# A change to a kernel

A Trainium2 kernel in raw Bass. Each change is traced through the code before it is run; then its result is given, and at the end why.

## The inputs

The reference program's inputs, by name, type and shape:

~~~text
x: float32 [16, 256, 32, 32]
L0_conv_Wp: float32 [768, 256]
L0_conv_bp: float32 [768]
L0_conv_Wo: float32 [256, 256]
L0_conv_bo: float32 [256]
L1_conv_norm_w: float32 [256]
L1_conv_norm_b: float32 [256]
L1_conv_qkv_w: float32 [768, 256]
L1_conv_proj_w: float32 [256, 256]
L1_conv_proj_b: float32 [256]
~~~

## The kernel

This version passes the check below. Parts that the changes do not touch are left out, as marked.

~~~python
import numpy as np
import concourse.bass as bass
import concourse.mybir as mybir
from contextlib import ExitStack
F32 = mybir.dt.float32
F32R = mybir.dt.float32r
ALU = mybir.AluOpType
ACT = mybir.ActivationFunctionType
AX = mybir.AxisListType
P = 128
B, C, HW = 16, 256, 32 * 32
HEADS, D = 4, 64
CC = C // P
JT = HW // P
HALF = 512
IT = HALF // P
GROUPS = 8
GSIZE = C // GROUPS
EPS = 1e-5
Q_SCALE = D ** -0.5
L1_SCALE = C ** -0.5
LEAD = 5
LAG = 2
POOL_NORM = (0,)
PRO, BODY, LAST = "prologue", "body", "last"
LOOPS = B - 1
def heads(*hs):
    return [("H", h, c) for h in hs for c in range(2)]
L1_UNITS = [("L", 0, 0), ("L", 0, 1)]
NEXT_TILES = [(("H", 2, 0), it) for it in range(IT)] + [(("H", 2, 1), 0)]
def tiles_of(units, gen):
    return [(u, it, gen) for u in units for it in range(IT)]
def make_slots(kind):
    if kind == PRO:
        lead_in, units, gap = 17, heads(0, 1), None
        fill = {0: "w0", 1: "w1", 2: "w2", 3: "w3", 4: "w4", 5: "w5",
                6: "Q0", 7: "K0", 8: "Va", 9: "Vb", 10: "Q1", 11: "K1"}
        do = {2: ["x0"], 4: ["x1"], 13: ["VS"]}
    elif kind == BODY:
        lead_in, units, gap = 0, heads(2, 3, 0, 1) + L1_UNITS, None
        fill = {5: "Q0", 6: "K0", 10: "Va", 11: "Vb", 12: "Q1", 13: "K1", 19: "W0", 20: "W1",
                22: "G1", 23: "G2", 25: "g0", 26: "g1", 28: "va", 29: "vb"}
        do = {0: ["x0"], 3: ["x1"], 8: ["O0"], 18: ["VS", "O1"], 21: ["s0"], 22: ["s1"],
              24: ["h0"], 25: ["h1"]}
    else:
        lead_in, units, gap = 0, heads(2, 3) + L1_UNITS, (16, 15)
        fill = {19: "W0", 20: "W1", 22: "G1", 23: "G2", 24: "g0", 25: "g1", 26: "va", 27: "vb"}
        do = {8: ["O0"], 18: ["O1"], 20: ["s0"], 21: ["s1"], 24: ["h0", "h1"]}
    real = tiles_of(units, 0)
    order = [None] * lead_in + real
    if gap:
        order = order[:gap[0]] + [None] * gap[1] + order[gap[0]:]
    following = [] if kind == LAST else [(u, it, 1) for u, it in NEXT_TILES]
    slots = []
    for s, t in enumerate(order):
        a = s + LEAD
        ahead = order[a] if a < len(order) else (following[a - len(order)] if a - len(order) < len(following) else None)
        slots.append(dict(tile=t, score=ahead, fill=fill.get(s), do=do.get(s, [])))
    return slots
SLOTS = {k: make_slots(k) for k in (PRO, BODY, LAST)}
def value_slots(slots, s):
    out = [s - LAG] if s >= LAG and slots[s - LAG]["tile"] else []
    if s == len(slots) - 1:
        out += [k for k in range(s - LAG + 1, s + 1) if slots[k]["tile"]]
    return out
def finished(slots, s):
    return [slots[k]["tile"][0] for k in value_slots(slots, s) if slots[k]["tile"][1] == IT - 1]
def ring_order(kind):
    out = []
    for sl in SLOTS[kind]:
        out += [sl["score"]] if sl["score"] else []
        out += [sl["fill"]] if sl["fill"] else []
    return out
def softmax_order(kind):
    out = [] if kind == PRO else [(*NEXT_TILES[-1], 0)]
    for sl in SLOTS[kind][:-1]:
        out += [sl["score"]] if sl["score"] else []
    return out
def per_slot(kind, of):
    return [x for s in range(len(SLOTS[kind])) for x in of(SLOTS[kind], s)]
def jts(slots, k):
    u, it, _ = slots[k]["tile"]
    return [(u, 2 * it), (u, 2 * it + 1)]
def order_of(pick):
    return {k: pick(k) for k in (PRO, BODY, LAST)}
def done_fills(kind, skip=()):
    return [sl["fill"] for sl in SLOTS[kind] if sl["fill"] and sl["fill"] not in skip]
def tasks(kind, names):
    return [d for sl in SLOTS[kind] for d in sl["do"] if d in names]
NO_HI = ("W0", "W1", "G1", "G2")
ORDER = {
    "ring_full": order_of(ring_order),
    "t_full": order_of(lambda k: per_slot(k, lambda sl, s: jts(sl, s) if sl[s]["tile"] else [])),
    "pv_done": order_of(lambda k: per_slot(k, lambda sl, s: [j for v in value_slots(sl, s) for j in jts(sl, v)])),
    "max_done": order_of(softmax_order),
    "exp_done": order_of(softmax_order),
    "rden_done": order_of(softmax_order),
    "norm_act": order_of(lambda k: [t for t in softmax_order(k) if t[1] not in POOL_NORM]),
    "norm_pool": order_of(lambda k: [t for t in softmax_order(k) if t[1] in POOL_NORM]),
    "hi_done": order_of(lambda k: done_fills(k, NO_HI)),
    "lo_done": order_of(done_fills),
    "acc_lower": order_of(lambda k: [u for u in per_slot(k, finished) if u[0] == "H"]),
    "acc_done": order_of(lambda k: per_slot(k, finished)),
    "split_hi": order_of(lambda k: tasks(k, ("x0", "x1", "VS", "O0", "O1", "h0", "h1"))),
    "split_lo": order_of(lambda k: tasks(k, ("x0", "x1", "O0", "O1", "h0", "h1"))),
    "v3_lo": order_of(lambda k: tasks(k, ("VS",))),
    "h_done": order_of(lambda k: tasks(k, ("h0", "h1"))),
    "stats_done": order_of(lambda k: tasks(k, ("s0", "s1"))),
    "dev_done": order_of(lambda k: ["dev"] if k != PRO else []),
    "rstd_done": order_of(lambda k: ["rstd"] if k != PRO else []),
}
assert len(ORDER["ring_full"][BODY]) % 2 == 0
class At:
    def __init__(self, kind, n):
        self.kind, self.n = kind, n
    def base(self, name):
        o = ORDER[name]
        if self.kind == PRO:
            return 0
        if self.kind == BODY:
            return self.n * len(o[BODY]) + len(o[PRO])
        return LOOPS * len(o[BODY]) + len(o[PRO])
    def back(self, name, key):
        before = [BODY] if self.kind == LAST else [PRO, BODY]
# ... lines 125 to 127 left out
    def of(self, name, key, previous=False):
        if previous:
            return self.base(name) - self.back(name, key)
        return self.base(name) + ORDER[name][self.kind].index(key) + 1
    def of_tile(self, name, tile):
        if tile in ORDER[name][self.kind]:
            return self.of(name, tile)
        return self.of(name, (tile[0], tile[1], 1), previous=True)
# ... lines 136 to 138 left out
def build_program(nc, x, Wp, bp, Wo, bo, norm_w, norm_b, qkv_w, proj_w, proj_b, out):
# ... lines 140 to 142 left out
    with ctx:
        def sb(name, shape, dt=F32):
            return ctx.enter_context(nc.sbuf_tensor(name, shape, dt))
        def sem(name):
            return ctx.enter_context(nc.semaphore(name))
        x_stage = sb("x_stage", [P, HW])
        resid = sb("resid", [P, CC, HW])
# ... lines 150 to 156 left out
        pt_hi = sb("pt_hi", [P, 4, HALF], F32R)
        pt_lo = sb("pt_lo", [P, 4, HALF], F32R)
        o_f = sb("o_f", [P, CC, HW])
# ... lines 160 to 171 left out
        bias0 = sb("bias0", [P, 3, CC])
        vecs = sb("vecs", [P, 4, CC])
# ... lines 174 to 195 left out
        ring = [ctx.enter_context(nc.psum_tensor(f"ring{i}", [P, HW], F32)) for i in range(2)]
        tbank = [ctx.enter_context(nc.psum_tensor(f"tbank{i}", [P, HALF], F32)) for i in range(2)]
        acc = [ctx.enter_context(nc.psum_tensor(f"acc{i}", [P, HALF], F32)) for i in range(2)]
        S = {name: sem(name) for name in ORDER}
        ring_full, t_full, pv_done = S["ring_full"], S["t_full"], S["pv_done"]
        max_done, exp_done, rden_done = S["max_done"], S["exp_done"], S["rden_done"]
        norm_act, norm_pool = S["norm_act"], S["norm_pool"]
        hi_done, lo_done, acc_lower, acc_done = S["hi_done"], S["lo_done"], S["acc_lower"], S["acc_done"]
        split_hi, split_lo, v3_lo, h_done = S["split_hi"], S["split_lo"], S["v3_lo"], S["h_done"]
        stats_done, dev_done, rstd_done = S["stats_done"], S["dev_done"], S["rstd_done"]
        thi_done, tlo_done = sem("thi_done"), sem("tlo_done")
# ... lines 207 to 211 left out
        CHAIN = 5
        block = ctx.enter_context(nc.Block())
        def buf(unit, it):
            return unit[2] * IT + it
        def image_passes(kind, n):
            return 0 if kind == PRO else n if kind == BODY else LOOPS
# ... lines 218 to 220 left out
        def projections(kind, n):
            return 1 if kind == PRO else n + 2
        def sp_part(sp, kind, n):
# ... lines 224 to 250 left out
            if kind == BODY:
                sp.wait_ge(split_lo, at.base("split_lo"))
                load_x(n + 1, 0)
            if kind != LAST:
                sp.wait_ge(split_lo, at.of("split_lo", "x0"))
                load_x(0 if kind == PRO else n + 1, 1)
                duplicate_k(0)
# ... lines 258 to 260 left out
            if kind != PRO:
                image = n if kind == BODY else B - 1
                for u in L1_UNITS:
                    sp.wait_ge(acc_done, at.of("acc_done", u))
                    cols = slice(u[2] * HALF, u[2] * HALF + HALF)
                    for cc in range(CC):
                        sp.dma_start(out_t[image, cc, :, cols], resid[:, cc, cols]).then_inc(stored, 16)
            if kind == LAST:
                sp.wait_ge(stored, B * 4 * 16)
            else:
                if kind == BODY:
                    sp.wait_ge(stored, (n + 1) * 4 * 16)
                for cc in range(CC):
                    sp.dma_start(resid[:, cc, :], x_t[0 if kind == PRO else n + 1, cc]).then_inc(resid_loaded, 16)
        def pe_part(pe, kind, n):
            at = At(kind, n)
# ... lines 277 to 283 left out
            def take_ring(key):
# ... lines 285 to 293 left out
                elif previous and old[:2] == NEXT_TILES[-1]:
                    pe.wait_ge(exp_done, at.of("exp_done", (*old[:2], 0)))
                else:
                    pe.wait_ge(exp_done, at.of("exp_done", old, previous))
                return ring[at.ring_buffer(key)]
            def scores(tile):
                (layer, h, c), it, gen = tile
                dst = take_ring(tile)
                q = slice((c * IT + it) * P, (c * IT + it + 1) * P)
                if layer == "H":
                    if c == 0 and it == 0 and h % 2 == 0:
                        pe.wait_ge(lo_done, at.of("lo_done", f"K{h // 2}"))
                        pe.wait_ge(k_dup[h // 2], projections(kind, n) * 4 * 16)
                    for j in range(2):
                        keys = slice(j * HALF, (j + 1) * HALF)
                        last = products(dst[:, keys], [(q_st[:, h, q], k_hh[:, h, keys]),
                                                       (q_st[:, h, q], k_ll[:, h, keys])])
                else:
                    if c == 0 and it == 0:
                        pe.wait_ge(lo_done, at.of("lo_done", "g1"))
                    for j in range(2):
                        keys = slice(j * HALF, (j + 1) * HALF)
                        last = products(dst[:, keys], [
                            (l[:, cc, q], r[:, cc, keys]) for cc in range(CC)
                            for l, r in ((og_hi, chan_hi), (og_hi, chan_lo), (og_lo, chan_hi))])
                last.then_inc(ring_full, 1)
# ... lines 320 to 326 left out
            def by_token(dst, half, w_hi, w_lo):
# ... lines 328 to 332 left out
                return last
            def filler(name):
                dst = take_ring(name)
                if name in ("w0", "w1"):
                    if name == "w0":
                        pe.wait_ge(w_loaded, 15 * 16)
                        pe.wait_ge(const_made, 5)
                    cc = int(name[1])
                    for t in range(6):
                        last = nc.tensor.transpose(dst[:, t * P:(t + 1) * P], raw_wp[:, t, cc * P:(cc + 1) * P], ident[:, :])
                elif name in ("w2", "w3"):
                    raw = raw_wo if name == "w2" else raw_pj
                    for cc in range(CC):
                        for a in range(2):
                            last = nc.tensor.transpose(dst[:, cc * C + a * P:cc * C + (a + 1) * P],
                                                       raw[:, a, cc * P:(cc + 1) * P], ident[:, :])
                elif name == "w4":
                    for m in range(CC):
                        last = products(dst[:, m * C:(m + 1) * C], [
                            (raw_l1[:, a, m * P:(m + 1) * P], raw_l1[:, 2 + a, :]) for a in range(2)])
                elif name == "w5":
                    pe.wait_ge(lo_done, at.of("lo_done", "w3"))
                    for m in range(CC):
                        last = products(dst[:, m * C:(m + 1) * C], [
                            (raw_l1[:, 4 + a, m * P:(m + 1) * P], pj_t[:, a, :]) for a in range(2)])
                elif name[0] in "QK":
                    t, pair = "QK".index(name[0]), int(name[1])
                    pe.wait_ge(split_hi, at.of("split_hi", "x1"))
                    pe.wait_ge(split_lo, at.of("split_lo", "x1"))
                    cols = slice(pair * P, (pair + 1) * P)
                    last = by_channel(dst, [wp_hi[:, cc, t, cols] for cc in range(CC)],
                                      [wp_lo[:, cc, t, cols] for cc in range(CC)], chan_hi, chan_lo)
                elif name[0] == "V":
                    last = by_token(dst, "ab".index(name[1]), [wp_hi[:, cc, 2, :] for cc in range(CC)],
                                    [wp_lo[:, cc, 2, :] for cc in range(CC)])
                elif name[0] == "W":
                    pe.wait_ge(split_hi, at.of("split_hi", "O1"))
                    pe.wait_ge(split_lo, at.of("split_lo", "O1"))
                    cols = slice(int(name[1]) * P, (int(name[1]) + 1) * P)
                    last = by_channel(dst, [wo_hi[:, cc, cols] for cc in range(CC)],
                                      [wo_lo[:, cc, cols] for cc in range(CC)], og_hi, og_lo)
                elif name == "G1":
                    pe.wait_ge(stats_done, at.of("stats_done", "s1"))
                    last = products(dst[:, 0:CC], [(gmean[:, :], mv[:, :, 0])])
                elif name == "G2":
                    pe.wait_ge(dev_done, at.of("dev_done", "dev"))
                    last = products(dst[:, 0:CC], [(gmean[:, :], spread[:, :])])
                elif name[0] == "g":
                    pe.wait_ge(split_hi, at.of("split_hi", "h1"))
                    pe.wait_ge(split_lo, at.of("split_lo", "h1"))
                    cols = slice(int(name[1]) * P, (int(name[1]) + 1) * P)
                    last = by_channel(dst, [a_hi[:, cc, cols] for cc in range(CC)],
                                      [a_lo[:, cc, cols] for cc in range(CC)], chan_hi, chan_lo)
                else:
                    last = by_token(dst, "ab".index(name[1]), [b_hi[:, cc, :] for cc in range(CC)],
                                    [b_lo[:, cc, :] for cc in range(CC)])
                last.then_inc(ring_full, 1)
            def transposes(s):
                u, it, _ = slots[s]["tile"]
                if it == 0:
                    pe.wait_ge(norm_act, at.of_tile("norm_act", (u, IT - 1, 0)))
                    pe.wait_ge(norm_pool, at.of_tile("norm_pool", (u, max(POOL_NORM), 0)))
                for u, jt in jts(slots, s):
                    i = ORDER["t_full"][kind].index((u, jt))
                    if i >= 2 or kind != PRO:
                        pe.wait_ge(tlo_done, at.base("t_full") + i - 1)
                    for q in range(IT):
                        last = nc.tensor.transpose(tbank[jt % 2][:, q * P:(q + 1) * P],
                                                   probs[:, buf(u, q), jt * P:(jt + 1) * P], ident[:, :])
                    last.then_inc(t_full, 1)
            def values(s):
                order = ORDER["acc_done"][kind]
                for u, jt in jts(slots, s):
                    i = ORDER["t_full"][kind].index((u, jt))
                    first, final = jt == 0, jt == JT - 1
                    if first:
                        k = order.index(u)
                        if u[0] == "L":
                            pe.wait_ge(acc_done, at.base("acc_done") + k)
                        elif kind != PRO and k < 2:
                            pe.wait_ge(acc_done, at.base("acc_done"))
                        elif k >= 2:
                            pe.wait_ge(acc_done, at.base("acc_done") + k - 1)
                        if u == ("H", 0, 0):
                            pe.wait_ge(lo_done, at.of("lo_done", "Vb"))
                        if u == ("H", 3, 0):
                            pe.wait_ge(v3_lo, at.base("v3_lo"))
                        if u == ("L", 0, 0):
                            pe.wait_ge(lo_done, at.of("lo_done", "vb"))
                    pe.wait_ge(thi_done, at.base("t_full") + i + 1)
                    hi, lo = pt_hi[:, jt % 4, :], pt_lo[:, jt % 4, :]
                    if u[0] == "H":
                        v = v_st[:, u[1], jt, :]
                        nc.tensor.matmul(acc[u[2]][:, :], v, hi, start=first, stop=False)
                        pe.wait_ge(tlo_done, at.base("t_full") + i + 1)
                        last = nc.tensor.matmul(acc[u[2]][:, :], v, lo, start=False, stop=final)
                    else:
                        for m in range(CC):
                            o = slice(m * P, (m + 1) * P)
                            products(acc[m][:, :], [(v1_hi[:, jt, o], hi), (v1_lo[:, jt, o], hi)],
                                     start=first, stop=False)
                        pe.wait_ge(tlo_done, at.base("t_full") + i + 1)
                        for m in range(CC):
                            o = slice(m * P, (m + 1) * P)
                            last = products(acc[m][:, :], [(v1_hi[:, jt, o], lo)], start=False, stop=final)
                    last.then_inc(pv_done, 1)
            for s, sl in enumerate(slots):
                todo = value_slots(slots, s)
                if todo[:1] == [s - LAG]:
                    values(s - LAG)
                if sl["tile"]:
                    transposes(s)
                rest = [v for v in todo if v != s - LAG]
                for v in rest[:-1]:
                    values(v)
                if sl["score"]:
                    scores(sl["score"])
                if sl["fill"]:
                    filler(sl["fill"])
                for v in rest[-1:]:
                    values(v)
        def act_part(act, kind, n):
            at = At(kind, n)
            slots = SLOTS[kind]
            def upper(dst, src, **kw):
                return nc.scalar.activation(dst, src, ACT.Identity, **kw)
            def exponent(tile):
                u, it, _ = tile
                act.wait_ge(max_done, at.of("max_done", tile))
                free_probs(act, at, tile)
                b = buf(u, it)
                nc.scalar.activation(probs[:, b, :], ring[ring_of(at, tile)][:, :], ACT.Exp, bias=negmax[:, b:b + 1],
                                     accum_out=den[:, b:b + 1]).then_inc(exp_done, 1)
            def normalise(tile):
                b = buf(*tile[:2])
                act.wait_ge(rden_done, at.of("rden_done", tile))
                nc.scalar.activation(probs[:, b, :], probs[:, b, :], ACT.Copy,
                                     scale=rden[:, b:b + 1]).then_inc(norm_act, 1)
            def fill_hi(name):
                src = ring[at.ring_buffer(name)]
                act.wait_ge(ring_full, at.of("ring_full", name))
                if name in ("w0", "w1"):
                    cc = int(name[1])
                    upper(wp_hi[:, cc, 0, :], src[:, 0:C], scale=Q_SCALE)
                    last = upper(wp_hi[:, cc, 1:3, :], src[:, C:3 * C].rearrange("p (t c) -> p t c", t=2))
                elif name == "w2":
                    last = upper(wo_hi[:, :, :], src[:, 0:2 * C].rearrange("p (t c) -> p t c", t=2))
                elif name == "w3":
                    last = upper(pj_t, src[:, 0:2 * C].rearrange("p (t c) -> p t c", t=2))
                elif name == "w4":
                    last = upper(a_hi[:, :, :], src[:, 0:2 * C].rearrange("p (t c) -> p t c", t=2), scale=L1_SCALE)
                elif name == "w5":
                    last = upper(b_hi[:, :, :], src[:, 0:2 * C].rearrange("p (t c) -> p t c", t=2))
                elif name[0] in "QK":
                    t, pair = "QK".index(name[0]), int(name[1])
                    dst = (q_st, k_hh)[t]
                    if kind == PRO:
                        if name == "Q0":
                            act.wait_ge(bias_scaled, 1)
                    else:
                        if pair == 0:
                            act.wait_ge(ring_full, at.base("ring_full") - ring_back(at, (("H", 1, 1), IT - 1, 0)))
                        else:
                            act.wait_ge(ring_full, at.of("ring_full", (("H", 3, 1), IT - 1, 0)))
                        if t == 1:
                            act.wait_ge(k_dup[pair], (projections(kind, n) - 1) * 4 * 16)
                    for hh in range(2):
                        rows = slice(D * hh, D * hh + D)
                        last = upper(dst[rows, 2 * pair + hh, :], src[rows, :], bias=bias0[rows, t, pair:pair + 1])
                elif name[0] == "V":
                    half = "ab".index(name[1])
                    if kind != PRO:
                        act.wait_ge(pv_done, at.of("pv_done", (("H", 2, 1), JT - 1)))
                    jt = slice(half * JT // 2, (half + 1) * JT // 2)
                    view = src[:, :].rearrange("p (j h d) -> p j h d", h=HEADS, d=D)
                    for h in range(HEADS - 1):
                        upper(v_st[:, h, jt, 0:D], view[:, :, h, :])
                    stage = x_stage[:, 0:JT * D].rearrange("p (j d) -> p j d", d=D)
                    if name == "Va":
                        act.wait_ge(split_lo, at.of("split_lo", "x1"))
                    last = nc.scalar.activation(stage[:, jt, :], view[:, :, HEADS - 1, :], ACT.Identity)
                elif name[0] == "g":
                    last = upper(og_hi[:, int(name[1]), :], src[:, :])
                else:
                    half = "ab".index(name[1])
                    last = upper(v1_hi[:, half * JT // 2:(half + 1) * JT // 2, :],
                                 src[:, :].rearrange("p (j c) -> p j c", c=C))
                last.then_inc(hi_done, 1)
            def task(name):
                if name in ("x0", "x1"):
                    cc = int(name[1])
                    if kind == BODY and cc == 0:
                        act.wait_ge(ring_full, at.base("ring_full") - ring_back(at, (("L", 0, 1), IT - 1, 0)))
                    act.wait_ge(x_loaded, x_loads(kind, n, cc))
                    upper(chan_hi[:, cc, :], x_stage[:, :]).then_inc(split_hi, 1)
                elif name == "VS":
                    if kind == BODY:
                        act.wait_ge(pv_done, at.of("pv_done", (("H", 3, 1), JT - 1)))
                    act.wait_ge(hi_done, at.of("hi_done", "Vb"))
                    upper(v_st[:, HEADS - 1, :, 0:D],
                          x_stage[:, 0:JT * D].rearrange("p (j d) -> p j d", d=D)).then_inc(split_hi, 1)
                elif name in ("O0", "O1"):
                    pair = int(name[1])
                    if pair == 0:
                        act.wait_ge(acc_done, at.base("acc_done") - acc_back(at, ("H", 1, 1)))
                    else:
                        act.wait_ge(acc_done, at.of("acc_done", ("H", 3, 1)))
                    if pair == 0 and kind != PRO:
                        act.wait_ge(ring_full, at.base("ring_full"))
                    upper(og_hi[:, pair, :], o_f[:, pair, :]).then_inc(split_hi, 1)
                elif name in ("h0", "h1"):
                    cc = int(name[1])
                    act.wait_ge(h_done, at.of("h_done", name))
                    if kind == BODY and cc == 0:
                        act.wait_ge(ring_full, at.of("ring_full", "K1"))
                    upper(chan_hi[:, cc, :], x_stage[:, :]).then_inc(split_hi, 1)
            if kind == PRO:
                act.wait_ge(vec_loaded, 10 * 16)
                nc.scalar.activation(bias0[:, 0, :], bias0[:, 0, :], ACT.Copy, scale=Q_SCALE).then_inc(bias_scaled, 1)
            for s, sl in enumerate(slots):
                tile = softmax_tile(kind, s)
                if tile:
                    exponent(tile)
                if sl["tile"]:
                    for u, jt in jts(slots, s):
                        i = ORDER["t_full"][kind].index((u, jt))
                        act.wait_ge(t_full, at.base("t_full") + i + 1)
                        if i >= 4 or kind != PRO:
                            act.wait_ge(pv_done, at.base("t_full") + i + 1 - 4)
                        upper(pt_hi[:, jt % 4, :], tbank[jt % 2][:, :]).then_inc(thi_done, 1)
                for u in finished(slots, s):
                    if u[0] == "H":
                        _, h, c = u
                        act.wait_ge(pv_done, at.of("pv_done", (u, JT - 1)))
                        if h == 0 and kind == BODY:
                            act.wait_ge(split_lo, at.of("split_lo", "O0"))
                        if h == 2 and c == 0:
                            act.wait_ge(split_lo, at.base("split_lo"))
                        nc.scalar.activation(o_f[D * (h % 2):D * (h % 2) + D, h // 2, c * HALF:(c + 1) * HALF],
                                             acc[c][D:2 * D, :], ACT.Identity).then_inc(acc_lower, 1)
                if tile and tile[1] not in POOL_NORM:
                    normalise(tile)
                if s > 0 and slots[s - 1]["fill"] and slots[s - 1]["fill"] not in NO_HI:
                    fill_hi(slots[s - 1]["fill"])
                for name in sl["do"]:
                    task(name)
        def dve_part(dve, kind, n):
            at = At(kind, n)
            slots = SLOTS[kind]
            links = [0]
            def link(instruction):
                links[0] += 1
                instruction.then_inc(chain, 1)
                dve.wait_ge(chain, image_passes(kind, n) * CHAIN + links[0])
            def lower(dst, src, hi, scale=None, bias=None):
                if scale is None and bias is None:
                    return nc.vector.tensor_tensor(dst, src, hi.bitcast(F32), ALU.subtract)
                if bias is None:
                    return nc.vector.scalar_tensor_tensor(dst, src, scale, hi.bitcast(F32), ALU.mult, ALU.subtract)
                return nc.vector.scalar_tensor_tensor(dst, src, bias, hi.bitcast(F32), ALU.add, ALU.subtract)
            def fill_lo(name):
                src = ring[at.ring_buffer(name)]
                if name in NO_HI:
                    dve.wait_ge(ring_full, at.of("ring_full", name))
                else:
                    dve.wait_ge(hi_done, at.of("hi_done", name))
                if name in ("w0", "w1"):
                    cc = int(name[1])
                    lower(wp_lo[:, cc, 0, :], src[:, 0:C], wp_hi[:, cc, 0, :], scale=Q_SCALE)
                    last = lower(wp_lo[:, cc, 1:3, :], src[:, C:3 * C].rearrange("p (t c) -> p t c", t=2),
                                 wp_hi[:, cc, 1:3, :])
                elif name == "w2":
                    last = lower(wo_lo[:, :, :], src[:, 0:2 * C].rearrange("p (t c) -> p t c", t=2), wo_hi[:, :, :])
                elif name == "w3":
                    last = nc.vector.memset(mhalf[:, :], -0.5)
                elif name == "w4":
                    last = lower(a_lo[:, :, :], src[:, 0:2 * C].rearrange("p (t c) -> p t c", t=2), a_hi[:, :, :],
                                 scale=L1_SCALE)
                elif name == "w5":
                    last = lower(b_lo[:, :, :], src[:, 0:2 * C].rearrange("p (t c) -> p t c", t=2), b_hi[:, :, :])
                elif name[0] == "Q":
                    pair = int(name[1])
                    for hh in range(2):
                        rows, other = slice(D * hh, D * hh + D), slice(D - D * hh, 2 * D - D * hh)
                        h = 2 * pair + hh
                        last = lower(q_st[other, h, :], src[rows, :], q_st[rows, h, :], bias=bias0[rows, 0, pair:pair + 1])
                elif name[0] == "K":
                    pair = int(name[1])
                    for hh in range(2):
                        rows, h = slice(D * hh, D * hh + D), 2 * pair + hh
                        last = lower(k_ll[rows, h, :], src[rows, :], k_hh[rows, h, :], bias=bias0[rows, 1, pair:pair + 1])
                elif name[0] == "V":
                    half = "ab".index(name[1])
                    jt = slice(half * JT // 2, (half + 1) * JT // 2)
                    view = src[:, :].rearrange("p (j h d) -> p j h d", h=HEADS, d=D)
                    for h in range(HEADS - 1):
                        last = lower(v_st[:, h, jt, D:2 * D], view[:, :, h, :], v_st[:, h, jt, 0:D])
                elif name[0] == "W":
                    m = int(name[1])
                    dve.wait_ge(resid_loaded, (image_passes(kind, n) + 1) * CC * 16)
                    last = nc.vector.scalar_tensor_tensor(resid[:, m, :], src[:, :], vecs[:, 0, m:m + 1],
                                                          resid[:, m, :], ALU.add, ALU.add)
                elif name == "G1":
                    last = nc.vector.tensor_copy(gm[:, :], src[:, 0:CC])
                elif name == "G2":
                    last = nc.vector.tensor_scalar(varp[:, :], src[:, 0:CC], EPS, None, ALU.add)
                elif name[0] == "g":
                    last = lower(og_lo[:, int(name[1]), :], src[:, :], og_hi[:, int(name[1]), :])
                else:
                    half = "ab".index(name[1])
                    jt = slice(half * JT // 2, (half + 1) * JT // 2)
                    last = lower(v1_lo[:, jt, :], src[:, :].rearrange("p (j c) -> p j c", c=C), v1_hi[:, jt, :])
                last.then_inc(lo_done, 1)
                if name == "G1":
                    dve.wait_ge(lo_done, at.of("lo_done", "G1"))
                    link(nc.vector.tensor_tensor(dev[:, :], mv[:, :, 0], gm[:, :], ALU.subtract))
                    link(nc.vector.tensor_tensor(dev2[:, :], dev[:, :], dev[:, :], ALU.mult))
                    nc.vector.tensor_tensor(spread[:, :], dev2[:, :], mv[:, :, 1], ALU.add).then_inc(dev_done, 1)
            def task(name):
                if name == "VS":
                    dve.wait_ge(split_hi, at.of("split_hi", "VS"))
                    stage = x_stage[:, 0:JT * D].rearrange("p (j d) -> p j d", d=D)
                    lower(v_st[:, HEADS - 1, :, D:2 * D], stage, v_st[:, HEADS - 1, :, 0:D]).then_inc(v3_lo, 1)
                elif name in ("s0", "s1"):
                    m = int(name[1])
                    dve.wait_ge(lo_done, at.of("lo_done", f"W{m}"))
                    nc.vector.bn_stats(bst[:, m, 0, :], resid[:, m, 0:HALF])
                    nc.vector.bn_stats(bst[:, m, 1, :], resid[:, m, HALF:HW])
                    dve.drain()
                    nc.vector.bn_aggr(mv[:, m, :], bst[:, m, :, :].rearrange("p a b -> p (a b)")).then_inc(stats_done, 1)
                elif name in ("h0", "h1"):
                    cc = int(name[1])
                    if cc == 0:
                        dve.wait_ge(rstd_done, at.of("rstd_done", "rstd"))
                        link(nc.vector.tensor_tensor(ga[:, :], rstd[:, :], vecs[:, 1, :], ALU.mult))
                        link(nc.vector.tensor_tensor(gam[:, :], gm[:, :], ga[:, :], ALU.mult))
                        link(nc.vector.tensor_tensor(gb[:, :], vecs[:, 2, :], gam[:, :], ALU.subtract))
                    else:
                        dve.wait_ge(split_lo, at.of("split_lo", "h0"))
                    nc.vector.tensor_scalar(x_stage[:, :], resid[:, cc, :], ga[:, cc:cc + 1], gb[:, cc:cc + 1],
                                            ALU.mult, ALU.add).then_inc(h_done, 1)
            if kind == PRO:
                dve.wait_ge(vec_loaded, 10 * 16)
            for s, sl in enumerate(slots):
                tile = softmax_tile(kind, s)
                if tile:
                    b = buf(*tile[:2])
                    dve.wait_ge(ring_full, ring_value(at, tile))
                    nc.vector.tensor_reduce(negmax[:, b:b + 1], ring[ring_of(at, tile)][:, :], axis=AX.X, op=ALU.max,
                                            negate=True).then_inc(max_done, 1)
                    dve.wait_ge(exp_done, at.of("exp_done", tile))
                    nc.vector.reciprocal(rden[:, b:b + 1], den[:, b:b + 1]).then_inc(rden_done, 1)
                if sl["tile"]:
                    for u, jt in jts(slots, s):
                        i = ORDER["t_full"][kind].index((u, jt))
                        dve.wait_ge(thi_done, at.base("t_full") + i + 1)
                        lower(pt_lo[:, jt % 4, :], tbank[jt % 2][:, :], pt_hi[:, jt % 4, :]).then_inc(tlo_done, 1)
                for u in finished(slots, s):
                    layer, h, c = u
                    cols = slice(c * HALF, (c + 1) * HALF)
                    if layer == "H":
                        dve.wait_ge(acc_lower, at.of("acc_lower", u))
                        rows = slice(D * (h % 2), D * (h % 2) + D)
                        o = o_f[rows, h // 2, cols]
                        nc.vector.scalar_tensor_tensor(o, acc[c][0:D, :], bias0[rows, 2, h // 2:h // 2 + 1], o,
                                                       ALU.add, ALU.add).then_inc(acc_done, 1)
                    else:
                        dve.wait_ge(pv_done, at.of("pv_done", (u, JT - 1)))
                        for m in range(CC):
                            last = nc.vector.scalar_tensor_tensor(resid[:, m, cols], acc[m][:, :], vecs[:, 3, m:m + 1],
                                                                  resid[:, m, cols], ALU.add, ALU.add)
                        last.then_inc(acc_done, 1)
                if s > 0 and slots[s - 1]["fill"]:
                    fill_lo(slots[s - 1]["fill"])
                for name in sl["do"]:
                    task(name)
        def pool_part(pool, kind, n):
            at = At(kind, n)
            slots = SLOTS[kind]
            if kind == PRO:
                pool.memset(ident[:, :], 0.0).then_inc(const_made, 1)
                pool.memset(gmean[:, :], 1.0 / GSIZE).then_inc(const_made, 1)
                pool.wait_ge(const_made, 2)
                pool.affine_select(out=ident[:, :], in_=ident[:, :], compare_op=ALU.not_equal, fill=1.0, base=0,
                                   pattern=[[-1, P]], channel_multiplier=1).then_inc(const_made, 1)
                g = gmean[:, :].rearrange("p (g c) -> p g c", c=GSIZE)
                pool.affine_select(out=g, in_=g, compare_op=ALU.is_ge, fill=0.0, base=0,
                                   pattern=[[-GSIZE, P // GSIZE], [0, GSIZE]], channel_multiplier=1).then_inc(const_made, 1)
                pool.wait_ge(const_made, 4)
                pool.affine_select(out=g, in_=g, compare_op=ALU.is_ge, fill=0.0, base=GSIZE - 1,
                                   pattern=[[GSIZE, P // GSIZE], [0, GSIZE]], channel_multiplier=-1).then_inc(const_made, 1)
            for s, sl in enumerate(slots):
                tile = softmax_tile(kind, s)
                if tile and tile[1] in POOL_NORM:
                    b = buf(*tile[:2])
                    pool.wait_ge(rden_done, at.of("rden_done", tile))
                    pool.tensor_tensor(probs[:, b, :], probs[:, b, :], rden[:, b:b + 1].to_broadcast([P, HW]), ALU.mult).then_inc(norm_pool, 1)
                if s > 0 and slots[s - 1]["fill"] == "G2":
                    pool.wait_ge(lo_done, at.of("lo_done", "G2"))
                    pool.tensor_tensor(rstd[:, :], varp[:, :], mhalf[:, :], ALU.pow).then_inc(rstd_done, 1)
                for name in sl["do"]:
                    if name[0] in "xOh":
                        cc = int(name[1])
                        hi, lo, src = ((og_hi, og_lo, o_f[:, cc, :]) if name[0] == "O" else
                                       (chan_hi, chan_lo, x_stage[:, :]))
                        pool.wait_ge(split_hi, at.of("split_hi", name))
                        pool.tensor_tensor(lo[:, cc, :], src, hi[:, cc, :].bitcast(F32), ALU.subtract).then_inc(split_lo, 1)
        def softmax_tile(kind, s):
            if s == 0:
                return None if kind == PRO else (*NEXT_TILES[-1], 0)
            return SLOTS[kind][s - 1]["score"]
        def ring_back(at, key):
            before = [BODY] if at.kind == LAST else [PRO, BODY]
            found = {len(ORDER["ring_full"][k]) - ORDER["ring_full"][k].index(key) - 1
                     for k in before if key in ORDER["ring_full"][k]}
            return min(found)
        def acc_back(at, unit):
            before = [BODY] if at.kind == LAST else [PRO, BODY]
            return min(len(ORDER["acc_done"][k]) - ORDER["acc_done"][k].index(unit) - 1 for k in before)
        def ring_value(at, tile):
            if tile in ORDER["ring_full"][at.kind]:
                return at.of("ring_full", tile)
            return at.of("ring_full", (tile[0], tile[1], 1), previous=True)
        def ring_of(at, tile):
            if tile in ORDER["ring_full"][at.kind]:
                return at.ring_buffer(tile)
            first = 0 if at.kind == PRO else len(ORDER["ring_full"][PRO])
            return (first - 1 - at.back("ring_full", (tile[0], tile[1], 1))) % 2
        def free_probs(act, at, tile):
            done = ORDER["t_full"][at.kind]
            u, it, gen = tile
            if gen == 1:
                units = [t[0] for t in (sl["tile"] for sl in SLOTS[at.kind]) if t and t[1] == 0]
                old = units[-2] if u[2] == 0 else units[-1]
                act.wait_ge(t_full, at.of("t_full", (old, JT - 1)))
                return
            units = [t[0] for t in (sl["tile"] for sl in SLOTS[at.kind]) if t and t[1] == 0]
            k = units.index(u) - 2
            if k >= 0:
                act.wait_ge(t_full, at.of("t_full", (units[k], JT - 1)))
            elif at.kind != PRO:
                act.wait_ge(t_full, at.base("t_full") + (k + 1) * JT)
        def whole(engine, part):
            part(engine, PRO, 0)
# ... lines 777 to 780 left out
        def _(sp):
            whole(sp, sp_part)
# ... lines 783 to 788 left out
        @block.vector
        def _(dve):
            whole(dve, dve_part)
        @block.tensor
        def _(pe):
            whole(pe, pe_part)
_INS = ['x', 'L0_conv_Wp', 'L0_conv_bp', 'L0_conv_Wo', 'L0_conv_bo', 'L1_conv_norm_w', 'L1_conv_norm_b',
        'L1_conv_qkv_w', 'L1_conv_proj_w', 'L1_conv_proj_b']
_OUTS = [((B, C, 32, 32), 'float32')]
def kernel(**inputs):
# ... lines 799 to 804 left out
    for name in _INS:
        a = _np.ascontiguousarray(inputs[name])
        arrays[f"in_{name}_dram"] = a
        args.append(nc.dram_tensor(f"in_{name}_dram", a.shape, _mybir.dt.from_np(a.dtype), kind="ExternalInput").ap())
    for i, (shape, dtype) in enumerate(_OUTS):
        dt = _mybir.dt.from_np(_np.dtype(dtype))
        args.append(nc.dram_tensor(f"out_{i}_dram", shape, dt, kind="ExternalOutput").ap())
# ... lines 812 to 816 left out
~~~

## The check

Each version is built for the chip and then run in the instruction-level simulator with its race detector on. The run must end, and the outputs must be finite and agree with the reference within bounds. A version can fail by a data race, a semaphore race, a deadlock, NaN or inf, wrong values, a read of memory that it has not written, or a refusal by the build. The simulator fills memory that was never written with NaN and refuses most reads of bytes that still belong to an earlier tile.

## Change 1, to the kernel above

~~~diff
--- before.py
+++ after.py
@@ -19,33 +19,33 @@
 EPS = 1e-5
 Q_SCALE = D ** -0.5
 L1_SCALE = C ** -0.5
-LEAD = 5
+LEAD = 6
 LAG = 2
-POOL_NORM = (0,)
+POOL_NORM = (0, 1, 2)
 PRO, BODY, LAST = "prologue", "body", "last"
 LOOPS = B - 1
 def heads(*hs):
     return [("H", h, c) for h in hs for c in range(2)]
 L1_UNITS = [("L", 0, 0), ("L", 0, 1)]
-NEXT_TILES = [(("H", 2, 0), it) for it in range(IT)] + [(("H", 2, 1), 0)]
+NEXT_TILES = [(("H", 2, i // IT), i % IT) for i in range(LEAD)]
 def tiles_of(units, gen):
     return [(u, it, gen) for u in units for it in range(IT)]
 def make_slots(kind):
     if kind == PRO:
-        lead_in, units, gap = 17, heads(0, 1), None
+        lead_in, units, gap = 12 + LEAD, heads(0, 1), None
         fill = {0: "w0", 1: "w1", 2: "w2", 3: "w3", 4: "w4", 5: "w5",
                 6: "Q0", 7: "K0", 8: "Va", 9: "Vb", 10: "Q1", 11: "K1"}
         do = {2: ["x0"], 4: ["x1"], 13: ["VS"]}
     elif kind == BODY:
         lead_in, units, gap = 0, heads(2, 3, 0, 1) + L1_UNITS, None
         fill = {5: "Q0", 6: "K0", 10: "Va", 11: "Vb", 12: "Q1", 13: "K1", 19: "W0", 20: "W1",
-                22: "G1", 23: "G2", 25: "g0", 26: "g1", 28: "va", 29: "vb"}
-        do = {0: ["x0"], 3: ["x1"], 8: ["O0"], 18: ["VS", "O1"], 21: ["s0"], 22: ["s1"],
-              24: ["h0"], 25: ["h1"]}
+                21: "G1", 22: "G2", 25: "g0", 26: "g1", 28: "va", 29: "vb"}
+        do = {0: ["x0"], 3: ["x1"], 8: ["O0"], 17: ["O1", "VS"], 19: ["s0"], 20: ["s1"],
+              22: ["h0"], 23: ["h1"]}
     else:
         lead_in, units, gap = 0, heads(2, 3) + L1_UNITS, (16, 15)
-        fill = {19: "W0", 20: "W1", 22: "G1", 23: "G2", 24: "g0", 25: "g1", 26: "va", 27: "vb"}
-        do = {8: ["O0"], 18: ["O1"], 20: ["s0"], 21: ["s1"], 24: ["h0", "h1"]}
+        fill = {18: "W0", 19: "W1", 20: "G1", 21: "G2", 22: "g0", 23: "g1", 24: "va", 26: "vb"}
+        do = {8: ["O0"], 17: ["O1"], 18: ["s0"], 19: ["s1"], 21: ["h0", "h1"]}
     real = tiles_of(units, 0)
     order = [None] * lead_in + real
     if gap:
@@ -68,14 +68,21 @@
 def ring_order(kind):
     out = []
     for sl in SLOTS[kind]:
-        out += [sl["score"]] if sl["score"] else []
         out += [sl["fill"]] if sl["fill"] else []
-    return out
-def softmax_order(kind):
-    out = [] if kind == PRO else [(*NEXT_TILES[-1], 0)]
-    for sl in SLOTS[kind][:-1]:
         out += [sl["score"]] if sl["score"] else []
     return out
+def softmax_tile(kind, s):
+    if s == 0:
+        return None if kind == PRO else (*NEXT_TILES[-1], 0)
+    return SLOTS[kind][s - 1]["score"]
+def norm_tile(kind, s):
+    if s == 0:
+        return None if kind == PRO else (*NEXT_TILES[-2], 0)
+    return softmax_tile(kind, s - 1)
+def softmax_order(kind):
+    return [t for t in (softmax_tile(kind, s) for s in range(len(SLOTS[kind]))) if t]
+def norm_order(kind):
+    return [t for t in (norm_tile(kind, s) for s in range(len(SLOTS[kind]))) if t]
 def per_slot(kind, of):
     return [x for s in range(len(SLOTS[kind])) for x in of(SLOTS[kind], s)]
 def jts(slots, k):
@@ -94,9 +101,9 @@
     "pv_done": order_of(lambda k: per_slot(k, lambda sl, s: [j for v in value_slots(sl, s) for j in jts(sl, v)])),
     "max_done": order_of(softmax_order),
     "exp_done": order_of(softmax_order),
-    "rden_done": order_of(softmax_order),
-    "norm_act": order_of(lambda k: [t for t in softmax_order(k) if t[1] not in POOL_NORM]),
-    "norm_pool": order_of(lambda k: [t for t in softmax_order(k) if t[1] in POOL_NORM]),
+    "rden_done": order_of(norm_order),
+    "norm_act": order_of(lambda k: [t for t in norm_order(k) if t[1] not in POOL_NORM]),
+    "norm_pool": order_of(lambda k: [t for t in norm_order(k) if t[1] in POOL_NORM]),
     "hi_done": order_of(lambda k: done_fills(k, NO_HI)),
     "lo_done": order_of(done_fills),
     "acc_lower": order_of(lambda k: [u for u in per_slot(k, finished) if u[0] == "H"]),
@@ -445,10 +452,10 @@
                 rest = [v for v in todo if v != s - LAG]
                 for v in rest[:-1]:
                     values(v)
+                if sl["fill"]:
+                    filler(sl["fill"])
                 if sl["score"]:
                     scores(sl["score"])
-                if sl["fill"]:
-                    filler(sl["fill"])
                 for v in rest[-1:]:
                     values(v)
         def act_part(act, kind, n):
@@ -550,16 +557,6 @@
                 act.wait_ge(vec_loaded, 10 * 16)
                 nc.scalar.activation(bias0[:, 0, :], bias0[:, 0, :], ACT.Copy, scale=Q_SCALE).then_inc(bias_scaled, 1)
             for s, sl in enumerate(slots):
-                tile = softmax_tile(kind, s)
-                if tile:
-                    exponent(tile)
-                if sl["tile"]:
-                    for u, jt in jts(slots, s):
-                        i = ORDER["t_full"][kind].index((u, jt))
-                        act.wait_ge(t_full, at.base("t_full") + i + 1)
-                        if i >= 4 or kind != PRO:
-                            act.wait_ge(pv_done, at.base("t_full") + i + 1 - 4)
-                        upper(pt_hi[:, jt % 4, :], tbank[jt % 2][:, :]).then_inc(thi_done, 1)
                 for u in finished(slots, s):
                     if u[0] == "H":
                         _, h, c = u
@@ -570,10 +567,21 @@
                             act.wait_ge(split_lo, at.base("split_lo"))
                         nc.scalar.activation(o_f[D * (h % 2):D * (h % 2) + D, h // 2, c * HALF:(c + 1) * HALF],
                                              acc[c][D:2 * D, :], ACT.Identity).then_inc(acc_lower, 1)
+                if sl["tile"]:
+                    for u, jt in jts(slots, s):
+                        i = ORDER["t_full"][kind].index((u, jt))
+                        act.wait_ge(t_full, at.base("t_full") + i + 1)
+                        if i >= 4 or kind != PRO:
+                            act.wait_ge(pv_done, at.base("t_full") + i + 1 - 4)
+                        upper(pt_hi[:, jt % 4, :], tbank[jt % 2][:, :]).then_inc(thi_done, 1)
+                tile = norm_tile(kind, s)
                 if tile and tile[1] not in POOL_NORM:
                     normalise(tile)
-                if s > 0 and slots[s - 1]["fill"] and slots[s - 1]["fill"] not in NO_HI:
-                    fill_hi(slots[s - 1]["fill"])
+                tile = softmax_tile(kind, s)
+                if tile:
+                    exponent(tile)
+                if sl["fill"] and sl["fill"] not in NO_HI:
+                    fill_hi(sl["fill"])
                 for name in sl["do"]:
                     task(name)
         def dve_part(dve, kind, n):
@@ -671,6 +679,21 @@
                         dve.wait_ge(split_lo, at.of("split_lo", "h0"))
                     nc.vector.tensor_scalar(x_stage[:, :], resid[:, cc, :], ga[:, cc:cc + 1], gb[:, cc:cc + 1],
                                             ALU.mult, ALU.add).then_inc(h_done, 1)
+            def take_result(u):
+                layer, h, c = u
+                cols = slice(c * HALF, (c + 1) * HALF)
+                if layer == "H":
+                    dve.wait_ge(acc_lower, at.of("acc_lower", u))
+                    rows = slice(D * (h % 2), D * (h % 2) + D)
+                    o = o_f[rows, h // 2, cols]
+                    nc.vector.scalar_tensor_tensor(o, acc[c][0:D, :], bias0[rows, 2, h // 2:h // 2 + 1], o,
+                                                   ALU.add, ALU.add).then_inc(acc_done, 1)
+                else:
+                    dve.wait_ge(pv_done, at.of("pv_done", (u, JT - 1)))
+                    for m in range(CC):
+                        last = nc.vector.scalar_tensor_tensor(resid[:, m, cols], acc[m][:, :], vecs[:, 3, m:m + 1],
+                                                              resid[:, m, cols], ALU.add, ALU.add)
+                    last.then_inc(acc_done, 1)
             if kind == PRO:
                 dve.wait_ge(vec_loaded, 10 * 16)
             for s, sl in enumerate(slots):
@@ -680,30 +703,25 @@
                     dve.wait_ge(ring_full, ring_value(at, tile))
                     nc.vector.tensor_reduce(negmax[:, b:b + 1], ring[ring_of(at, tile)][:, :], axis=AX.X, op=ALU.max,
                                             negate=True).then_inc(max_done, 1)
-                    dve.wait_ge(exp_done, at.of("exp_done", tile))
+                tile = norm_tile(kind, s)
+                if tile:
+                    b = buf(*tile[:2])
+                    dve.wait_ge(exp_done, at.of_tile("exp_done", tile))
                     nc.vector.reciprocal(rden[:, b:b + 1], den[:, b:b + 1]).then_inc(rden_done, 1)
+                done = finished(slots, s)
+                urgent = s + 1 < len(slots) and any(
+                    slots[v]["tile"][0][0] == "L" for v in value_slots(slots, s + 1))
+                for u in done if urgent else []:
+                    take_result(u)
                 if sl["tile"]:
                     for u, jt in jts(slots, s):
                         i = ORDER["t_full"][kind].index((u, jt))
                         dve.wait_ge(thi_done, at.base("t_full") + i + 1)
                         lower(pt_lo[:, jt % 4, :], tbank[jt % 2][:, :], pt_hi[:, jt % 4, :]).then_inc(tlo_done, 1)
-                for u in finished(slots, s):
-                    layer, h, c = u
-                    cols = slice(c * HALF, (c + 1) * HALF)
-                    if layer == "H":
-                        dve.wait_ge(acc_lower, at.of("acc_lower", u))
-                        rows = slice(D * (h % 2), D * (h % 2) + D)
-                        o = o_f[rows, h // 2, cols]
-                        nc.vector.scalar_tensor_tensor(o, acc[c][0:D, :], bias0[rows, 2, h // 2:h // 2 + 1], o,
-                                                       ALU.add, ALU.add).then_inc(acc_done, 1)
-                    else:
-                        dve.wait_ge(pv_done, at.of("pv_done", (u, JT - 1)))
-                        for m in range(CC):
-                            last = nc.vector.scalar_tensor_tensor(resid[:, m, cols], acc[m][:, :], vecs[:, 3, m:m + 1],
-                                                                  resid[:, m, cols], ALU.add, ALU.add)
-                        last.then_inc(acc_done, 1)
-                if s > 0 and slots[s - 1]["fill"]:
-                    fill_lo(slots[s - 1]["fill"])
+                for u in [] if urgent else done:
+                    take_result(u)
+                if sl["fill"]:
+                    fill_lo(sl["fill"])
                 for name in sl["do"]:
                     task(name)
         def pool_part(pool, kind, n):
@@ -722,12 +740,12 @@
                 pool.affine_select(out=g, in_=g, compare_op=ALU.is_ge, fill=0.0, base=GSIZE - 1,
                                    pattern=[[GSIZE, P // GSIZE], [0, GSIZE]], channel_multiplier=-1).then_inc(const_made, 1)
             for s, sl in enumerate(slots):
-                tile = softmax_tile(kind, s)
+                tile = norm_tile(kind, s)
                 if tile and tile[1] in POOL_NORM:
                     b = buf(*tile[:2])
                     pool.wait_ge(rden_done, at.of("rden_done", tile))
                     pool.tensor_tensor(probs[:, b, :], probs[:, b, :], rden[:, b:b + 1].to_broadcast([P, HW]), ALU.mult).then_inc(norm_pool, 1)
-                if s > 0 and slots[s - 1]["fill"] == "G2":
+                if sl["fill"] == "G2":
                     pool.wait_ge(lo_done, at.of("lo_done", "G2"))
                     pool.tensor_tensor(rstd[:, :], varp[:, :], mhalf[:, :], ALU.pow).then_inc(rstd_done, 1)
                 for name in sl["do"]:
@@ -737,10 +755,6 @@
                                        (chan_hi, chan_lo, x_stage[:, :]))
                         pool.wait_ge(split_hi, at.of("split_hi", name))
                         pool.tensor_tensor(lo[:, cc, :], src, hi[:, cc, :].bitcast(F32), ALU.subtract).then_inc(split_lo, 1)
-        def softmax_tile(kind, s):
-            if s == 0:
-                return None if kind == PRO else (*NEXT_TILES[-1], 0)
-            return SLOTS[kind][s - 1]["score"]
         def ring_back(at, key):
             before = [BODY] if at.kind == LAST else [PRO, BODY]
             found = {len(ORDER["ring_full"][k]) - ORDER["ring_full"][k].index(key) - 1
~~~

### Trace

1. Hunks in order, without judgement.
 - Constants: `LEAD` 5→6; `POOL_NORM` is now (0, 1, 2); `NEXT_TILES` has six entries and ends at (("H",2,1),1). The prologue `lead_in` is 18. BODY and LAST fills and tasks W, G, s, h, O1, VS move earlier.
 - `ring_order`: the fill now precedes the score within a slot. `softmax_tile` becomes module-level; `norm_tile` and `norm_order` are new and lag softmax by one slot.
 - `ORDER`: `rden_done`, `norm_act` and `norm_pool` use `norm_order`.
 - PE: `filler` runs before `scores`.
 - ACT: slot order is acc evacuation, pt_hi, normalise, exponent, fill_hi of the same slot, tasks.
 - DVE: the reciprocal moves to `norm_tile`; `take_result` runs before or after the pt_lo work depending on `urgent`; fill_lo is same-slot.
 - Pool: uses `norm_tile`; rstd is computed in G2's own slot.

2. Orders at the seams. BODY has 40 tiles. Slots 0..33 score tiles 6..39, and slots 34..39 score H20 it0..3 and H21 it0,1 as generation 1. PRO has 18+16=34 slots and scores from slot 12, with slots 28..33 scoring the same six. Softmax reaches following[4] in the last slot; the next part's slot 0 takes (H21,1,0). Norm reaches following[3]; slot 0 then takes `NEXT_TILES[-2]` = (H21,0,0), and slot 1 takes (H21,1,0). No tile is skipped or repeated.

3. Does every lookup exist? DVE in BODY slot 0 needs `at.of_tile("exp_done", (H21,0,0))`. That key is absent, so generation 1 of the previous part is used, at distance 0 from the end in both PRO and BODY. PE slot 0 needs norm_act for (H20,3) and norm_pool for (H20,2); each is last in its previous order, again distance 0. H21's (…,3,0) and (…,2,0) are in BODY's own order. The body of `back` is partly left out; the distances agree, so no ambiguity is offered to it.

4. Ring parity. BODY: 40 scores + 14 fills = 54, even, so the assert holds. PRO: 12+22=34. The last score is the last ring entry in both, since no fill sits in the last slot, so `ring_of` gives (34−1−0)%2=1 for the first body. That agrees with entry 33. `take_ring` and `ring_buffer` are partly left out; the printed branch for `NEXT_TILES[-1]` waits for exp_done of generation 0, which fits BODY slot 1, where entry 1 reuses that buffer.

5. Could fill-before-score deadlock two ring buffers? In BODY slot 5 the ring sequence is s3, s4, Q0, s5. Q0 needs exp of s3 (ACT slot 4). s5 needs exp of s4, in ACT slot 5, which first waits only on values from slots up to 5 and transposes(5), all issued on PE before s5. Slot 6: K0 needs lo_done Q0 (DVE slot 5); s6 needs exp s5. ACT's fill_hi needs the fill, which PE issues before the score. No cycle.

6. Does the larger lead overwrite live probs? There are eight buffers. Unit k's it 0 is scored in slot 4k−6 and exponentiated in 4k−5; unit k−2 finishes its transposes in that same slot, 4k−5. `free_probs` waits t_full for that unit, and PE transposes before scoring. ACT now places the exponent after its pt_hi work, so tbank is released first. Middle trip, k=8 (L00): exp slot 27, H10's last transposes slot 27. Generation 1: H20 exp in slot 35 waits (L00,7), transposed in 35; H21 it0 in slot 39 waits (L01,7), transposed in 39. BODY's own H21 tiles have k=−1 and wait for base t_full. All are met.

7. Normalisation timing. (u,3) is scored in start−3, softmaxed in start−2 and normalised in start−1. PE waits for norm_act of it 3 and norm_pool of it 2; Pool handles 0, 1, 2 in order, and its count covers all three. As the Trainium skill's GPSIMD page warns, Pool instructions are no barrier between cores; here every hand-over is by completion semaphore and each core keeps its own partitions. den and rden reuse lies behind the same exp → t_full → norm → rden chain, eight tiles apart; negmax reuse lies behind DVE's own earlier `exp_done` wait for the old tile. Pool operands are all SBUF.

8. Is LEAD 6 too early for L1? BODY slot 26 now holds both g1 and the score of tile 32 (L00,0), which waits lo_done g1. PE runs the filler first; ACT slot 26 runs exponent(s25) then fill_hi(g1); DVE slot 26 runs fill_lo(g1). None needs s26, so it closes only because of the new order. In LAST, L00 is in slot 31 and scored in 25, with g1 at 23. vb at 26 takes va's buffer, and s26 waits exp of s25, done in ACT slot 26. va and vb precede the first L values (slot 33), which also wait lo_done vb.

9. Norm chain, BODY. H31 finishes in slot 17: ACT evacuates, DVE takes the result, then ACT O1 waits acc_done. VS waits pv_done (H31,7), also slot 17; order O1, VS matches `tasks`. W0 19 then s0 19: fill_lo precedes the task on DVE. W1 and s1 20; G1 21 waits stats s1; G2 22 waits dev_done from DVE slot 21. DVE slot 22 does fill_lo(G2), then h0 waits rstd_done; Pool slot 22 first needs rden, already issued in that DVE slot, then G2. h1 in 23 waits split_lo h0. LAST: W0/s0 18, W1/s1 19, G1 20, G2 and h0,h1 21; DVE's h1 waits Pool's h0, fed by ACT's h0 task, which precedes its h1 wait. No cycle.

10. h0 writes x_stage after DVE passed split_hi VS (ACT's read done) and its own wait for `lo_done` of G1, which covers its earlier VS lower. ACT h0 writes chan_hi after `ring_full` of K1. g0 waits h1's split_hi and split_lo, and is in slot 25 (LAST 22). Loads in `sp_part` are partly left out; the printed ones wait split_lo, and the order x0, x1, O0, O1, h0, h1 is kept.

11. Same-slot fills and V/Q/K. Va at slot 10 waits pv_done (H21,7), values slot 9, and K0/Q0 wait base−ring_back of (H11,3). PRO gives 6 after it; BODY gives more; min 6 is exact for the first and merely later for the rest, still before base. Q1 at 12 waits (H31,3), scored in slot 9. `duplicate_k` is partly left out; its consumers at slots 10 and 34 come later than K0 and K1.

12. Accumulators. L00 values start in BODY slot 34 and need base+8, H11 finishing in slot 33. ACT evacuates at the slot's head once PE's values(31) are in; DVE takes it urgently before pt_lo. ACT needs nothing from DVE for that, so acc_lower arrives. L00 finishes in 37, L01 starts in 38 and needs base+9. Slot 39: PE does values(37), transposes, values(38), score, values(39); DVE's slot-39 pt_lo precedes take_result because `urgent` is false at the end. Had it been urgent, the wait on pv_done would have hung; `s + 1 < len(slots)` closes that.

13. PSUM conflicts. acc: ACT before DVE via acc_lower, PE after acc_done. tbank: thi then tlo, then PE. ring: max_done before exp, hi_done before lo. Each pair keeps its semaphore, and each semaphore still has one incrementing engine, in `ORDER`'s order.

14. Weighing: no fault was found. The riskiest access is the exponent in slot 4k−5 overwriting probs whose last transposes are in the same slot; `act.wait_ge(t_full, at.of("t_full", (units[k], JT - 1)))` closes it, with PE transposing before scoring. The residual risk is in the left-out `take_ring`, `back` and `sp_part` lines. The forecast is that the version passes.

Verdict before the run: it passes the check (chance of passing: 88 in 100).

### Result

The version deadlocked.

~~~text
DeadlockException: Deadlock detected!
simulate(): machine quiescent with 18 timeline(s) still parked — deadlock:
  Core 0: ACT waits for PE, PE waits for ACT.
  The program has branches, so an instruction said to be still to come may never run.
  Core 0: ACT is stuck at I-625 (Activation, kernel.py:568): pv_done (Sem102) is 30 and must be >= 32. PE I-3456 (Matmult, kernel.py:435) would add 1, but c
~~~

## Trying a fix

ACT waits for `pv_done` 32 and sees 30; the text about PE's I-3456 is cut off. The prologue has four units of eight `pv_done` counts, so 32 is (H,1,1)'s last. Its tiles fill slots 18 to 33, and the last slot runs `values(31)`, `values(32)` and `values(33)`, giving 28, 30 and 32. `values(33)` needs `thi_done` from slot 33's `pt_hi` copies. The change moved the `finished` loop ahead of those copies, so ACT waits for products that need its own next instructions. A repair must put the copies first where a slot finishes its own tile. Deferring evacuation in the last slot alone keeps the early order elsewhere. BODY and LAST end with L units, which ACT skips; DVE's `urgent` is already false there.

~~~diff
--- before.py
+++ after.py
@@ -558,5 +558,6 @@
                 nc.scalar.activation(bias0[:, 0, :], bias0[:, 0, :], ACT.Copy, scale=Q_SCALE).then_inc(bias_scaled, 1)
             for s, sl in enumerate(slots):
-                for u in finished(slots, s):
+                last_slot = s == len(slots) - 1
+                def take_lower(u):
                     if u[0] == "H":
                         _, h, c = u
@@ -568,4 +569,6 @@
                         nc.scalar.activation(o_f[D * (h % 2):D * (h % 2) + D, h // 2, c * HALF:(c + 1) * HALF],
                                              acc[c][D:2 * D, :], ACT.Identity).then_inc(acc_lower, 1)
+                for u in [] if last_slot else finished(slots, s):
+                    take_lower(u)
                 if sl["tile"]:
                     for u, jt in jts(slots, s):
@@ -575,4 +578,6 @@
                             act.wait_ge(pv_done, at.base("t_full") + i + 1 - 4)
                         upper(pt_hi[:, jt % 4, :], tbank[jt % 2][:, :]).then_inc(thi_done, 1)
+                for u in finished(slots, s) if last_slot else []:
+                    take_lower(u)
                 tile = norm_tile(kind, s)
                 if tile and tile[1] not in POOL_NORM:
~~~

In slot 33 the copies need only `pv_done` 27 and 28, which `values(31)` supplies. DVE then produces `pt_lo`, PE reaches 32, and ACT evacuates before DVE's late `take_result`. No count or `ORDER` entry changes, and every other slot keeps its order. The remaining risk is a fault in BODY or LAST that the stopped prologue hid, perhaps in a left-out line; the printed seams and waits close when recounted, so passing is likely. Chance of passing: 85 in 100.

The patched version passed the check.

The run confirms that the wait cycle is gone and that no second fault shows in the check; the patched version was not run on a chip. The patch cures the fault and gives up the early evacuation only in the prologue's last slot. Moving the loop behind the copies in every slot would also close the cycle but undo more. The forecast's "need only `pv_done` 27 and 28" omits `t_full` 31 and 32, which `transposes(33)` supplies.

## Why change 1 failed

The rule comes from the code: a wait placed ahead of the same engine's own increments cannot depend on them. Before the change, ACT's `pt_hi` loop stood before the evacuation in every slot, which protected the last one. The Trainium skill's tensor engine page gives ScalarE a strict FIFO queue, so a chip would hang too (not run).

The trace in hindsight. Step 12 is true of BODY slot 33 but too narrow. It says "ACT evacuates at the slot's head once PE's values(31) are in" and "ACT needs nothing from DVE for that", and tests the last slot only in BODY, where the finished unit is L. It even saw that an early `pv_done` wait on DVE would hang there, and that `s + 1 < len(slots)` prevents it. The same question was never put to ACT, whose moved loop has no such guard, nor to the prologue, which ends on an H unit.

Step 5 reasons about ACT's waits from a middle slot, and step 13 checks that semaphores exist, not that they can be reached. Step 14 is false in "no fault was found" and where it puts the residual risk in the left-out lines: the cycle can be read from printed code, and the patched version passes with those lines untouched. Two details are also inexact but play no part in the deadlock: step 1 lists W among what moves earlier, yet in BODY the fills `W0` and `W1` stay at slots 19 and 20, and the "only" of step 5 leaves out ACT's wait for `split_lo` at its base, since H20 finishes in BODY slot 5.

To carry over. When a wait is moved ahead of other work on the same in-order engine, evaluate it wherever it runs, and above all in the last slot of every part (prologue, body, last), where drained values may depend on increments that engine has yet to issue.
